# A change to a kernel

A Trainium2 kernel in Tile. Each change is traced through the code before it is run; then its result is given, and at the end why.

## The reference

~~~python
import numpy as np
import jax
import jax.numpy as jnp
def _softmax(x, axis=-1):
    return jax.nn.softmax(x, axis=axis)
def _gelu(x):
    return jax.nn.gelu(x, approximate=True)
def _silu(x):
    return jax.nn.silu(x)
def _sigmoid(x):
    return jax.nn.sigmoid(x)
def _layernorm(x, axis=-1, eps=1e-5):
    m = jnp.mean(x, axis=axis, keepdims=True)
    v = jnp.var(x, axis=axis, keepdims=True)
    return (x - m) / jnp.sqrt(v + eps)
def _scatter_add(tgt, idx, src, axis=0):
    return tgt.at[idx].add(src)
def _segment_sum(src, seg, n):
    return jax.ops.segment_sum(src, seg, n)
kernel_name = 'mk_conv_seq_d2_conv_nhwc256_c2f12c'
def setup_inputs(seed: int = 0):
    np.random.seed(seed)
    _w = jnp.asarray
    def _rec_inputs():
        import jax
        import jax.numpy as jnp
        _gk = jax.random.key(seed)
        x = -0.0002928 + 1 * jax.random.normal(jax.random.fold_in(_gk, 1), (4, 64, 64, 256), jnp.float32)
        return x
    x = _rec_inputs()
    def _L0_conv_setup():
        import jax, jax.numpy as jnp
        import numpy as np
        B, H, W, C = (4, 64, 64, 256)
        CQK, CV = (C // 8, C // 2)
        key = jax.random.key(seed)
        ks = jax.random.split(key, 5)
        s = lambda cin: 1.0 / np.sqrt(cin)
        return {'x': jax.random.normal(ks[0], (B, H, W, C), jnp.float32), 'Wf': jax.random.normal(ks[1], (C, CQK), jnp.float32) * s(C), 'bf': jnp.zeros((CQK,), jnp.float32), 'Wg': jax.random.normal(ks[2], (C, CQK), jnp.float32) * s(C), 'bg': jnp.zeros((CQK,), jnp.float32), 'Wh': jax.random.normal(ks[3], (C, CV), jnp.float32) * s(C), 'bh': jnp.zeros((CV,), jnp.float32), 'Wo': jax.random.normal(ks[4], (CV, C), jnp.float32) * s(CV), 'bo': jnp.zeros((C,), jnp.float32)}
    _L0_conv_all = _L0_conv_setup()
    _L0_conv_in = {k: v for k, v in _L0_conv_all.items() if k in ('Wf', 'bf', 'Wg', 'bg', 'Wh', 'bh', 'Wo', 'bo', )}
    del _L0_conv_all
    def _L1_conv_setup():
        import jax, jax.numpy as jnp
        import numpy as np
        EPS = 1e-05
        def _layer_norm(x, g, b):
            m = jnp.mean(x, axis=-1, keepdims=True)
            v = jnp.var(x, axis=-1, keepdims=True)
            return (x - m) * jax.lax.rsqrt(v + EPS) * g + b
        key = jax.random.key(seed)
        ks = jax.random.split(key, 16)
        B, N, E, H = (2, 64, 256, 8)
        F = 2 * E
        s = 1.0 / np.sqrt(E)
        return {'x_in': jax.random.normal(ks[0], (B, N, N, E), jnp.float32), 'Wq': jax.random.normal(ks[1], (E, E), jnp.float32) * s, 'Wk': jax.random.normal(ks[2], (E, E), jnp.float32) * s, 'Wv1': jax.random.normal(ks[3], (E, E), jnp.float32) * s, 'Wv2': jax.random.normal(ks[4], (E, E), jnp.float32) * s, 'Wo': jax.random.normal(ks[5], (E, E), jnp.float32) * s, 'ln_agg_g': jnp.ones((E,), jnp.float32), 'ln_agg_b': jnp.zeros((E,), jnp.float32), 'W1': jax.random.normal(ks[6], (E, F), jnp.float32) * s, 'b1': jnp.zeros((F,), jnp.float32), 'W2': jax.random.normal(ks[7], (F, E), jnp.float32) * (1.0 / np.sqrt(F)), 'b2': jnp.zeros((E,), jnp.float32), 'ln_out_g': jnp.ones((E,), jnp.float32), 'ln_out_b': jnp.zeros((E,), jnp.float32)}
    _L1_conv_all = _L1_conv_setup()
    _L1_conv_in = {k: v for k, v in _L1_conv_all.items() if k in ('Wq', 'Wk', 'Wv1', 'Wv2', 'Wo', 'ln_agg_g', 'ln_agg_b', 'W1', 'b1', 'W2', 'b2', 'ln_out_g', 'ln_out_b', )}
    del _L1_conv_all
    return {
        "x": x,
        "L0_conv_Wf": _L0_conv_in["Wf"],
        "L0_conv_bf": _L0_conv_in["bf"],
        "L0_conv_Wg": _L0_conv_in["Wg"],
        "L0_conv_bg": _L0_conv_in["bg"],
        "L0_conv_Wh": _L0_conv_in["Wh"],
        "L0_conv_bh": _L0_conv_in["bh"],
        "L0_conv_Wo": _L0_conv_in["Wo"],
        "L0_conv_bo": _L0_conv_in["bo"],
        "L1_conv_Wq": _L1_conv_in["Wq"],
        "L1_conv_Wk": _L1_conv_in["Wk"],
        "L1_conv_Wv1": _L1_conv_in["Wv1"],
        "L1_conv_Wv2": _L1_conv_in["Wv2"],
        "L1_conv_Wo": _L1_conv_in["Wo"],
        "L1_conv_ln_agg_g": _L1_conv_in["ln_agg_g"],
        "L1_conv_ln_agg_b": _L1_conv_in["ln_agg_b"],
        "L1_conv_W1": _L1_conv_in["W1"],
        "L1_conv_b1": _L1_conv_in["b1"],
        "L1_conv_W2": _L1_conv_in["W2"],
        "L1_conv_b2": _L1_conv_in["b2"],
        "L1_conv_ln_out_g": _L1_conv_in["ln_out_g"],
        "L1_conv_ln_out_b": _L1_conv_in["ln_out_b"],
    }
def reference(x, L0_conv_Wf, L0_conv_bf, L0_conv_Wg, L0_conv_bg, L0_conv_Wh, L0_conv_bh, L0_conv_Wo, L0_conv_bo, L1_conv_Wq, L1_conv_Wk, L1_conv_Wv1, L1_conv_Wv2, L1_conv_Wo, L1_conv_ln_agg_g, L1_conv_ln_agg_b, L1_conv_W1, L1_conv_b1, L1_conv_W2, L1_conv_b2, L1_conv_ln_out_g, L1_conv_ln_out_b):
    import jax
    import jax.numpy as jnp
    def _L0_conv_ref(x, Wf, bf, Wg, bg, Wh, bh, Wo, bo):
        import jax, jax.numpy as jnp
        import numpy as np
        B, H, W, C = (4, 64, 64, 256)
        CQK, CV = (C // 8, C // 2)
        b, h, w, c = x.shape
        hw = h * w
        xt = x.reshape(b, hw, c)
        f = xt @ Wf + bf
        g = xt @ Wg + bg
        v = xt @ Wh + bh
        s = jnp.einsum('bqd,bkd->bqk', g, f)
        beta = jax.nn.softmax(s, axis=-1)
        o = jnp.einsum('bqk,bkd->bqd', beta, v)
        o = o @ Wo + bo
        return x + o.reshape(b, h, w, c)
    def _L1_conv_ref(x_in, Wq, Wk, Wv1, Wv2, Wo, ln_agg_g, ln_agg_b, W1, b1, W2, b2, ln_out_g, ln_out_b):
        import jax, jax.numpy as jnp
        import numpy as np
        EPS = 1e-05
        def _layer_norm(x, g, b):
            m = jnp.mean(x, axis=-1, keepdims=True)
            v = jnp.var(x, axis=-1, keepdims=True)
            return (x - m) * jax.lax.rsqrt(v + EPS) * g + b
        B, N, _, E = x_in.shape
        H = 8
        d_k = E // H
        q = (x_in @ Wq).reshape(B, N, N, H, d_k)
        k = (x_in @ Wk).reshape(B, N, N, H, d_k)
        v1 = (x_in @ Wv1).reshape(B, N, N, H, d_k)
        v2 = (x_in @ Wv2).reshape(B, N, N, H, d_k)
        scores = jnp.einsum('bilhd,bljhd->biljh', q, k) / np.sqrt(d_k)
        att = jax.nn.softmax(scores, axis=2)
        out = jnp.einsum('biljh,bilhd,bljhd->bijhd', att, v1, v2)
        attn_out = out.reshape(B, N, N, E) @ Wo
        h = x_in + attn_out
        h = _layer_norm(h, ln_agg_g, ln_agg_b)
        mlp = jax.nn.relu(h @ W1 + b1) @ W2 + b2
        h = mlp + h
        return _layer_norm(h, ln_out_g, ln_out_b)
    def _gn(v, G=32, eps=1e-5):
        B_, H_, W_, C_ = v.shape
        g = v.reshape(B_, H_, W_, G, C_ // G)
        m = jnp.mean(g, axis=(1, 2, 4), keepdims=True)
        s = jnp.var(g, axis=(1, 2, 4), keepdims=True)
        return ((g - m) / jnp.sqrt(s + eps)).reshape(v.shape)
    def _ln_c(v, eps=1e-6):
        m = jnp.mean(v, axis=-1, keepdims=True)
        s = jnp.var(v, axis=-1, keepdims=True)
        return (v - m) / jnp.sqrt(s + eps)
    def _ln_t(v, eps=1e-5):
        m = jnp.mean(v, axis=-1, keepdims=True)
        s = jnp.var(v, axis=-1, keepdims=True)
        return (v - m) / jnp.sqrt(s + eps)
    def _to_tokens(v):
        B_, H_, W_, C_ = v.shape
        return v.reshape(B_, H_ * W_, C_)
    def _from_tokens(t, like):
        return t.reshape(like.shape)
    x = _L0_conv_ref(x, L0_conv_Wf, L0_conv_bf, L0_conv_Wg, L0_conv_bg, L0_conv_Wh, L0_conv_bh, L0_conv_Wo, L0_conv_bo)
    x = _L1_conv_ref(x, L1_conv_Wq, L1_conv_Wk, L1_conv_Wv1, L1_conv_Wv2, L1_conv_Wo, L1_conv_ln_agg_g, L1_conv_ln_agg_b, L1_conv_W1, L1_conv_b1, L1_conv_W2, L1_conv_b2, L1_conv_ln_out_g, L1_conv_ln_out_b)
    return x
~~~

## The kernel

This version passes the check below. Parts that the changes do not touch are left out, as marked.

~~~python
import math
from contextlib import ExitStack
import concourse.bass as bass
import concourse.tile as tile
from concourse import mybir
from concourse.bass import ts
from concourse.masks import make_identity
from concourse._compat import with_exitstack
F32 = mybir.dt.float32
BF16 = mybir.dt.bfloat16
PART = mybir.dt.float32r
AF = mybir.ActivationFunctionType
ALU = mybir.AluOpType
AX = mybir.AxisListType
P = 128
C = 256
CQK = 32
T = 4096
N = 64
D = 32
NPAIR = 4
IG = 8
NIG = N // IG
QB = 512
NQB = T // QB
NP = T // 256
# ... lines 27 to 36 stand in the diff
    A04/1 z0/1 W1/1 R03/1 V1/1 fi/2 S0 z1/1 t1/1 so/1 R06/1 R00/1 c1/1 sa A03/1 R07/1 R02/1 A06/1 A02/1 A00/1
    rr/1 pp/1 W0 R01/1 A07/1 A01/1 fo/1 fa T01/1 R12/1 t0 T00/1 R17/1 h1/-1 sf/1 R13/1 h0/-1 f0/1 ht f1/1 R16/1
    hU A13/1 hT A12/1 A17/1 R11/1 c0 R10/1 m0 V0
""".split()
ORDER0 = """
    A21/2 g1/2 S3/1 W1/1 A27/2 A23/2 A26/2 a1/2 V3/2 A24/2 R32/2 b1/2 m1/2 T20/2 c3/2 t0/1 v2/2 n1/2 R25/2 A25/2
    R33/2 sp0/1 T21/2 A32/2 R34/2 R36/2 R30/2 A33/2 e00/1 u2/2 e01/1 o1/2 R31/2 g2/2 c0/1 R37/2 A34/2 A36/2
    A30/2 A31/2 A37/2 V0/1 R35/2 T30/2 t1/1 R00/1 p1/2 a2/2 b2/2 A35/2 R03/1 T31/2 sf0/1 A00/1 R02/1 g0/1 f0/1
    a0/1 b0/1 R05/1 f1/1 R07/1 A05/1 A03/1 v3/2 R06/1 u3/2 m0/1 S2/1 W2/1 c1/1 v0/1 V1/1 R01/1 A02/1 n0/1 R04/1
    A07/1 A01/1 A04/1 R12/1 u0/1 A06/1 T00/1 sp1/1 T01/1 R13/1 R15/1 R14/1 A13/1 e10/1 e11/1 t2/1 R10/1 A12/1
    R17/1 V2/1 A15/1 A14/1 A10/1 R16/1 R11/1 S0 R22/1 W3/1 g3/2 c2/1 W0 A17/1 R27/1 A11/1 v1/1 R20/1 a3/2 b3/2
    u1/1 o0/1 p0/1 S1 R21/1 T10/1 t3/1 A16/1 T11/1 A20/1 R23/1 A22/1 R24/1 R26/1
""".split()
@with_exitstack
def attention_then_triangle_kernel(
    ctx: ExitStack,
    tc: tile.TileContext,
    x, Wf, bf, Wg, bg, Wh, bh, Wo0, bo,
    Wq, Wk, Wv1, Wv2, Wo1, lag, lab, W1, b1, W2, b2, log_, lob,
    out,
):
    nc = tc.nc
    NB = x.shape[0]
    xf = x.rearrange("b h w c -> b (h w) c")
    outf = out.rearrange("b h w c -> b (h w) c")
    const = ctx.enter_context(tc.tile_pool(name="const", bufs=1))
    big = ctx.enter_context(tc.tile_pool(name="big", bufs=1))
    work = ctx.enter_context(tc.tile_pool(name="work", bufs=2))
    small = ctx.enter_context(tc.tile_pool(name="small", bufs=3))
    dram = ctx.enter_context(tc.tile_pool(name="dram", bufs=2, space=bass.MemoryType.DRAM))
    psA = ctx.enter_context(tc.tile_pool(name="psA", bufs=2, space=bass.MemoryType.PSUM))
    psB = ctx.enter_context(tc.tile_pool(name="psB", bufs=2, space=bass.MemoryType.PSUM))
    psC = ctx.enter_context(tc.tile_pool(name="psC", bufs=2, space=bass.MemoryType.PSUM))
    def pa(name):
        return psA.tile([P, 2, 512], F32, tag="a", name=name)
    def pb(name):
        return psB.tile([P, 512], F32, tag="b", name=name)
    def pc(name):
        return psC.tile([P, 512], F32, tag="c", name=name)
    def ctile(shape, name):
# ... lines 77 to 91 left out
    def fetch(queue, **a):
        if queue is None:
            later.append(lambda: nc.gpsimd.dma_start(**a))
# ... lines 95 to 120 left out
    w1_sb = wload(W1, "w1", 2, 2 * C)
# ... lines 122 to 130 left out
    def add_b2():
        b2_bc = work.tile([P, C], F32, tag="st", name="b2_bc", bufs=3)
# ... lines 133 to 149 left out
        for cc in range(2):
# ... lines 151 to 153 left out
    lims = ctile([P, 2, NB], "lims")
# ... lines 155 to 160 left out
    class Front:
        def alloc(self, name):
            if name == "g":
                self.gT = [big.tile([P, T // 2], PART, tag="v2", name="gT", bufs=4) for _ in range(2)]
            elif name in ("lo", "hi"):
# ... lines 166 to 168 left out
                self.fT.append(big.tile([P, T // 2], PART, name="fT", **where))
                self.v.append(big.tile([P, NKC // 2, P], F32, name="v", **where))
            else:
                if name == "x0":
                    self.yT = []
                self.yT.append(big.tile([P, T], F32, tag="S", name="yT", bufs=2))
# ... lines 175 to 193 left out
    def parts_tile(**where):
        return work.tile([P, 2, 2, P], F32, name="gf", **where)
# ... lines 196 to 207 left out
    def front0(b):
# ... lines 209 to 211 left out
        d = dram.tile([8, P, 2, 2, P], F32, tag="ahgf", name="ahgf", bufs=NB)
        xt = [work.tile([P, 8, C], F32, tag="R", name="xt", bufs=3) for _ in range(3)]
        xt.append(work.tile([P, 8, C], F32, tag="Rp", name="xt"))
# ... lines 215 to 253 left out
    class Ahead:
        def __init__(self):
            shapes = {"x": [C, T], "v": [P, NKC, P], "gf": [8, P, 2, 2, P]}
            self.d = {
                b: {n: dram.tile(sh, F32, tag="ah" + n, name="ah" + n, bufs=NB) for n, sh in shapes.items()}
                for b in range(1, NB)
            }
            self.n = 8 * (NB - 1)
            self.raw, self.xT, self.vp, self.gf, self.t = {}, {}, {}, {}, {}
            self.parts = None
        def bring(self, s):
            t = self.raw[s] = work.tile([P, 2, 4 * C], F32, tag="R", name="xr", bufs=3)
# ... lines 266 to 279 left out
        def load(self, s):
            if s < self.n:
                for cc, (tag, bufs) in enumerate((("hT", 2), ("st", 3))):
                    t = self.xT[s, cc] = work.tile([P, 512], F32, tag=tag, name="xT", bufs=bufs)
# ... lines 284 to 292 left out
        def valued(self, s):
            t = work.tile([P, 4, P], F32, tag="s4", name="va")
# ... lines 295 to 299 left out
        def factored(self, s):
            if self.parts is None:
                self.parts = work.tile([P, 2, 2, 2, P], F32, tag="hid", name="gf", bufs=1)
            self.t[s] = self.parts[:, s % 2]
# ... lines 304 to 311 left out
                F.alloc("g")
            if step == 28:
                F.alloc("lo")
                nc.sync.dma_start(out=F.v[0], in_=d["v"][:, 0:16, :])
            if step == 29:
                F.alloc("x0")
            if 29 <= step < 31:
                half = ts(step - 29, T // 2)
                nc.sync.dma_start(out=F.yT[0][:, half], in_=d["x"][0:P, half])
            if step == 32:
                F.alloc("hi")
                for r in range(4):
                    spread_f(F, r, d["gf"], 1)
                nc.sync.dma_start(out=F.v[1], in_=d["v"][:, 16:32, :])
                F.alloc("x1")
                nc.sync.dma_start(out=F.yT[1], in_=d["x"][P : 2 * P, :])
        def spread(self, F, b, step):
            d = self.d[b]["gf"]
            if 24 <= step < 28:
                for half in range(2):
                    spread_g(F, step - 24, d, half)
            if 28 <= step < 30:
                for r in (0, 1) if step == 28 else (2, 3):
                    spread_f(F, r, d, 0)
    def v1_half(ps, ys, m):
        for n in range(4):
            for cc in range(2):
                nc.tensor.matmul(
                    ps[:, ts(n, P)], ys[cc][:, ts(n, P)], wv1_sb[:, cc, ts(m, P)],
                    start=(cc == 0), stop=(cc == 1),
                )
    def store_v1(io, q, m, st, queue=nc.sync):
        queue.dma_start(
            out=io["v1"][ts(q, 512), ts(m, P)].rearrange("(n p) c -> p n c", p=P),
            in_=st.rearrange("p (n c) -> p n c", n=4),
        )
    class Late:
        def __init__(self, L):
            self.L, self.io, self.q = L, L.io, None
            self.ps, self.stored, self.fetched, self.room = {}, 0, 0, False
# ... lines 352 to 358 stand in the diff
            self.used = 0
        def made(self, q):
            self.used += 1
            if self.used == 2 and q + 1 < NQB:
                self.load(q + 1)
        def word(self, w, q):
            if not 0 <= q < NQB:
                return
            if w == "m":
                ps = self.ps[w, q] = pb("v2p")
                for cc in range(2):
                    nc.tensor.matmul(ps, wv2_sb[:, cc, ts(1, P)], self.y[cc], start=(cc == 0), stop=(cc == 1))
                self.made(q)
            elif w == "o":
                ps = self.ps[w, q] = pb("v1p")
                v1_half(ps, self.y, 1)
                self.made(q)
            else:
                st = work.tile([P, 512], F32, tag="sx", name="sx", bufs=1)
                if w == "n":
                    nc.scalar.copy(st, self.ps.pop(("m", q)))
                    nc.sync.dma_start(
                        out=self.io["v2"][ts(q, 8), ts(1, P), :].rearrange("l c j -> c l j"),
                        in_=st.rearrange("p (l j) -> p l j", j=N),
                    )
                    self.stored = q + 1
                    self.fetch()
                else:
                    nc.scalar.copy(st, self.ps.pop(("o", q)))
                    store_v1(self.io, q, 1, st)
        def fetch(self):
            if self.room and self.fetched < self.stored:
                self.L.fetch_rows(2, 8 * self.fetched, 8 * self.stored)
                self.fetched = self.stored
    def layer0(b, F, safe, rest, ahead):
        yT, gT, fT = F.yT, F.gT, F.fT
        late = b == 0
        io = {n: dram.tile([C, T], F32, tag=n, name=n) for n in ("k", "y")}
        io["q"] = dram.tile([C, 2, N, 32], F32, tag="q", name="q")
        io["v2"] = dram.tile([N, C, N], F32, tag="v2", name="v2d")
        io["v1"] = dram.tile([T, C], F32, tag="v1", name="v1d")
        io["yt"] = dram.tile([T, C], F32, tag="yt", name="yt")
# ... lines 401 to 405 left out
        def max_row(mx):
# ... lines 407 to 413 left out
            row = work.tile([P, QB], BF16, tag="attP", name="row")
# ... lines 415 to 427 left out
        def score(g, r):
# ... lines 429 to 441 left out
            if r == 0:
                e[g] = work.tile([P, 4, QB], F32, tag="k8", name="e")
# ... lines 444 to 448 left out
        def values(g, ahead):
            qb, k = divmod(g, 8)
            tt, n = divmod(k, 4)
            if k == 0:
                o_ps[qb] = pc("o")
                esum[qb] = work.tile([P, 4, QB], F32, tag="Rp", name="esum")
# ... lines 455 to 466 left out
            if k == 7:
                halves = esum[qb]
                nc.vector.tensor_tensor(halves[:, 0:2], halves[:, 0:2], halves[:, 2:4], ALU.add)
                if qb == last:
                    nc.vector.tensor_tensor(halves[:, 2], halves[:, 0], halves[:, 1], ALU.add)
                    return
                part = parts_of[qb] = work.tile([P, 2, QB], PART, tag="hid", name="part", bufs=1)
# ... lines 474 to 476 left out
        def norm(qb):
            den, part = pb("den") if qb < last else pa("den")[:, 0, :], esum.pop(qb)[:, 2, :]
            if qb < last:
# ... lines 480 to 484 left out
            rec = work.tile([P, QB], F32, tag="es", name="rec0")
            nc.vector.reciprocal(rec, den)
            oT[qb] = work.tile([P, QB], F32, tag="hT", name="oT")
            nc.vector.tensor_tensor(oT[qb], o_ps.pop(qb), rec, ALU.mult)
            ends[qb] = ((den, ALU.min), (part, ALU.max))
        def bounds(qb):
            for j, (t, op) in enumerate(ends.pop(qb)):
                if not safe:
                    c0 = 256 + 2 * qb + j
                    nc.vector.tensor_reduce(dens[:, c0 : c0 + 1], t, AX.X, op)
        def y(qb, cc):
            return yT[cc][:, ts(qb, QB)] if qb < last else stage[2][:, 2 + cc, :]
# ... lines 497 to 506 left out
        def turn_y(qb, **where):
            t = work.tile([P, 16, 2, 32], F32, name="yr", **where)
            for cc in range(2):
                rows = y(qb, cc).rearrange("p (k t) -> p k t", t=32)
                for k in range(4):
                    nc.vector.transpose(t[:, ts(k, 4), cc, :], rows[:, ts(k, 4), :])
            def kept():
                for r in range(4):
                    nc.sync.dma_start(
                        out=io["yt"][ts(qb, QB), ts(r, 64)].rearrange("(k t) c -> t k c", t=32),
                        in_=t[ts(r, 32)].rearrange("t k h c -> t k (h c)"),
                    )
            return kept
        def staged(st):
            return work.tile([P, 512], F32, tag="st", name="st", bufs=3) if st is None else st
        def proj(qb, name, m, ps=None, st=None, queue=nc.sync):
# ... lines 523 to 546 left out
        def proj1_half(qb, st=None, queue=nc.sync):
# ... lines 548 to 551 left out
        def proj1(qb, m, ps=None, st=None, queue=nc.sync):
# ... lines 553 to 563 left out
                in_=st.rearrange("p (n c) -> p n c", n=2),
            )
        def proj_qk(qk, st):
            ys = [y(last, cc) for cc in range(2)]
            halves = [[t.rearrange("p (i o l) -> p o i l", o=2, l=32)[:, lh] for t in ys] for lh in range(2)]
            ps = [pb("projq"), pb("projk"), pb("projq")]
            def two_halves(ps, w, cols, moving):
                for cc in range(2):
                    for lh in range(2):
                        nc.tensor.matmul(
                            ps[ts(lh, 64), :], w[:, cc, cols[lh]], moving[lh][cc], start=(cc == 0), stop=(cc == 1)
                        )
            one, two = slice(0, 64), slice(64, 128)
            two_halves(ps[0][:, 0:256], wq_sb, (one, one), halves)
            two_halves(ps[1], wk_sb, (two, one), (ys, ys))
            nc.scalar.mul(qk[0][:, 1792:2048], ps[0][:, 0:256], scale1)
            nc.scalar.copy(qk[1][64:128, 1536:2048], ps[1][64:128, :])
            two_halves(ps[2][:, 0:256], wq_sb, (two, two), halves)
            nc.scalar.copy(st[0:64, 0, :], ps[1][0:64, :])
            nc.scalar.dma_start(out=io["k"][64:128, ts(last, QB)], in_=st[0:64, 0, :])
            nc.scalar.mul(st[:, 1, 0:256], ps[2][:, 0:256], scale1)
            for lh in range(2):
                nc.scalar.dma_start(
                    out=io["q"][64:128, lh, ts(last, 8), :].rearrange("c i l -> c (i l)"),
                    in_=st[ts(lh, 64), 1, 0:256],
                )
        parts = [
            [norm, bounds],
            [output],
            [lambda qb: proj(qb, "q", 0)],
            [lambda qb: proj(qb, "k", 0), lambda qb: proj(qb, "v2", 0)],
            [lambda qb: proj1(qb, 0)],
            [lambda qb: proj1(qb, 1), lambda qb: proj(qb, "q", 1)],
            [lambda qb: proj(qb, "k", 1)],
            [lambda qb: proj(qb, "v2", 1)],
        ]
        if late:
            parts[3] = [lambda qb: proj(qb, "k", 0)]
            parts[4] = [lambda qb: proj(qb, "v2", 0)]
            parts[5] = [proj1_half]
# ... lines 604 to 610 stand in the diff
        for g in range(8 * NQB):
            qb, k = divmod(g, 8)
            if b == 0 and not safe:
                for load in later[3 * g : 3 * g + 3]:
                    load()
                if g == 6:
                    fold_bias()
                if g == 20:
                    add_b2()
            if safe and k == 0 and qb + 1 < NQB:
                mx, todo = pieces(qb + 1)
                for qc, t in todo:
                    max_piece(qc, t, mx)
                row[qb + 1] = max_row(mx)
            values(g, g + 1 < 8 * NQB)
            if qb > 0 and not (qb == last and k >= 6 + late):
                for part in parts[k]:
                    part(qb - 1)
            if late and g % 2 == 0 and 0 <= g // 2 - 2 < ahead.n:
                ahead.bring(g // 2 - 2)
# ... lines 631 to 643 stand in the diff
                L.fetch_v1(0)
                L.fetch_v1(1)
            if qb == last and k == 5:
                if b > 0:
                    rest.load(NP * (b - 1))
                L.fetch_qk(0, True)
        L.fetch_v2(0, 0)
        old, t0 = b > 0, NP * (b - 1)
        stage = [work.tile([P, 4, QB], F32, tag="R", name="stage", bufs=3) for _ in range(3)]
        norm(last)
        if late:
            for s in range(2):
                ahead.load(s)
        if old:
            for n in range(2):
                rest.heads(t0, n, psum=pc)
        proj(last - 1, "k", 1, None, stage[0][:, 0, :])
        output(last)
        if not late:
            proj(last - 1, "v2", 1, None, stage[0][:, 1, :])
        proj_qk(L.qk[0], stage[0][:, 2:4, :])
        if old:
            rest.stats_a(t0)
            rest.roots(0, 2)
            rest.polish(0, 2, nc.gpsimd)
        bounds(last)
        if turned_ahead(b):
            L.owed = turn_y(last, tag="k8")
        proj(last, "v2", 0, None, stage[1][:, 0, :], nc.scalar)
        L.fetch_v2(0, 1)
        mps = {}
        def score(u):
            L.scores(0, u)
            L.take_scores()
        def values1(m):
            proj1(last, m, None, stage[1][:, 1 + m, :], nc.scalar)
        def hidden(h):
            if old:
                for fc in (2 * h, 2 * h + 1):
                    mps[fc] = rest.hidden(t0, fc)
                for fc in (2 * h, 2 * h + 1):
                    rest.rectify(t0, fc, mps[fc])
        score(0)
        if old:
            rest.affine_a(t0)
        if late:
            proj1_half(last, stage[1][:, 1, :], nc.scalar)
# ... lines 691 to 693 left out
        if old:
            rest.turn(t0)
            rest.load(t0 + 1)
            rest.normed(t0)
            (rest.carried if b == NB - 1 else rest.carried_off)(t0)
# ... lines 699 to 703 left out
        proj(last, "q", 1, None, stage[1][:, 3, :], nc.scalar)
        L.sums(0)
        proj(last, "k", 1, None, None, nc.scalar)
# ... lines 707 to 710 left out
        if not late:
            proj(last, "v2", 1, None, None, nc.scalar)
        if old:
            for n in range(2):
                rest.heads(t0 + 1, n)
            rest.load(t0 + 2)
# ... lines 717 to 719 left out
    class Layer1:
# ... lines 721 to 727 left out
        def fetch_qk(self, pair, first=False):
            io, rows = self.io, ts(pair, 64)
            qk = self.qk[pair] = [big.tile([P, 2048], F32, tag="qk", name=name, bufs=2) for name in ("q", "k")]
            n = 56 if first else 64
# ... lines 732 to 755 left out
        def scores(self, pair, u):
# ... lines 757 to 761 left out
            sp = pa("sp").rearrange("p o (l i) -> p o l i", i=N)
            for n in range(8):
                for h in range(2):
                    for lh in range(2):
                        rows = slice(64 * lh + 32 * h, 64 * lh + 32 * h + 32)
                        nc.tensor.matmul(
                            sp[ts(h, 64), lh, n, :], k[rows, u * 8 + n, :], q[rows, u * 8 + n, :],
                            start=True, stop=True,
                        )
            self.sp = (pair, u, sp)
        def take_scores(self, *halves):
            pair, u, sp = self.sp
            for lh in halves or (0, 1):
                l0 = lh * 32 + u * 8
                nc.scalar.activation(
                    self.S[pair][:, :, l0 : l0 + 8].rearrange("p i l -> p l i"), sp[:, lh],
# ... lines 778 to 794 left out
        def weights(self, step):
            rows, rec = self.rec.pop(step)
            e = self.e[step] = work.tile([P, IG, N], F32, tag="es", name="es")
# ... lines 798 to 814 left out
        def copy_weights(self, step):
            att, k = self.att[step][0], self.npool(step)
            attP = work.tile([P, 3, N], F32, tag="attP", name="attP")
            nc.scalar.copy(attP[:, 0:k, :], att.rearrange("p n (h j) -> p (n h) j", h=2)[:, 8 - k : 8, :])
            self.att[step] = (att, attP)
        def fetch_v1(self, step):
# ... lines 821 to 823 left out
            self.v1[step] = work.tile([P, 4, 2 * D], F32, tag="v1c", name="v1c")
# ... lines 825 to 828 left out
        def stationary(self, step):
            w, v1 = wsel[step % 2], self.v1.pop(step)
            for i2 in range(2):
                half = slice(64 * i2, 64 * i2 + 64)
                for h in range(2):
                    c0 = 32 * h + 8 * i2
                    nc.scalar.copy(
                        w[half, :, :, c0 : c0 + 8], v1[half, :, ts(h, D)].rearrange("p n (c d) -> p n c d", d=8)
# ... lines 837 to 840 left out
        def product(self, step, m):
            n, h = divmod(m, 2)
            att, attP = self.att[step]
            k = self.npool(step)
            if m >= 8 - k:
                R = work.tile([P, D, N], F32, tag="Rp", name="Rp")
                eng, src = nc.gpsimd, attP[:, m - 8 + k, :]
            else:
                R = work.tile([P, D, N], F32, tag="R", name="R", bufs=3)
                eng, src = nc.vector, att[:, n, ts(h, 64)]
            v2 = self.v2[step // NIG]
            eng.tensor_tensor(R, src.unsqueeze(1).to_broadcast([P, D, N]), v2[h], ALU.mult)
            self.R[step, m] = R
        def accumulate(self, step, m):
            n, h = divmod(m, 2)
            accs, begun = self.acc[step], self.begun[step]
            if accs[n // 2] is None:
                accs[n // 2] = pa("acc")
            acc, w, R = accs[n // 2], wsel[step % 2], self.R.pop((step, m))
            for c in range(4):
                nc.tensor.matmul(
                    acc[32 * c : 32 * c + 32, n % 2, :], w[:, n, c, 16 * h : 16 * h + 32],
                    R[:, ts(c, 8), :].rearrange("p d j -> p (d j)"),
                    start=n not in begun, stop=n in begun,
                )
            begun.add(n)
        def take(self, step, np):
            if step not in self.ao:
                self.ao[step] = work.tile([P, 4, 8, N], F32, tag="k8", name="ao")
            nc.scalar.copy(
                self.ao[step][:, ts(np, 2)].rearrange("p k d j -> p k (d j)"), self.acc[step][np]
            )
        def store(self, step):
            pair, ig = divmod(step, NIG)
            ao = self.ao.pop(step)
            for d in range(8):
                r0 = pair * 64 + d * 8
                nc.sync.dma_start(
                    out=self.aT[r0 : r0 + 8, :, ts(ig, 4), :].rearrange("r o n j -> (r o) n j"),
# ... lines 880 to 886 stand in the diff
            self.A, self.yt, self.htp = {}, {}, {}
            self.h, self.hT, self.hT2, self.hid, self.z, self.zp, self.hps = {}, {}, {}, {}, {}, {}, {}
            self.mv = self.rs = None
            self.raw, self.both, self.settled = {}, {}, {}
        def put_off(self, tt, part, src):
            b, t = divmod(tt, NP)
            if b not in self.raw:
                self.raw[b] = dram.tile([NP, P, 2, 2, C], F32, tag="raw", name="raw")
            nc.sync.dma_start(out=self.raw[b][t][:, part], in_=src)
        def carried_off(self, tt):
            self.put_off(tt, 0, self.h.pop(tt))
        def summed_off(self, tt):
            self.put_off(tt, 1, self.z.pop(tt))
        def recall(self, tt):
            b, t = divmod(tt, NP)
            self.both[tt] = work.tile([P, 2, 2, C], F32, tag="R", name="hz", bufs=3)
            nc.sync.dma_start(out=self.both[tt], in_=self.raw[b][t])
        def settle(self, tt):
            both = self.both.pop(tt)
            h, z = both[:, 0], both[:, 1]
            nc.vector.tensor_tensor(h, h, lag_bc.unsqueeze(1).to_broadcast([P, 2, C]), ALU.mult)
            nc.vector.tensor_tensor(h, h, lb2_bc.unsqueeze(1).to_broadcast([P, 2, C]), ALU.add)
            nc.vector.tensor_tensor(z, z, h, ALU.add)
            self.z[tt] = z
            self.stats(z, 2)
            self.settled[tt] = self.mv
            self.mv = None
        def rooted(self, tt):
            self.mv = self.settled.pop(tt)
            self.roots(2, 4)
            self.settled[tt], self.mv = (self.mv, self.rs), None
        def polished(self, tt):
            self.mv, self.rs = self.settled.pop(tt)
            self.polish(2, 4, nc.vector)
            self.settled[tt] = self.rn
        def scaled(self, tt):
            self.rn = self.settled.pop(tt)
            self.affine(self.z[tt], self.z[tt], 2)
        def load(self, tt, far=False):
            b, t = divmod(tt, NP)
            if b >= len(self.ios):
                return
            io = self.ios[b]
            if far:
                tag = ("v2", "S", "qk")[t % 3]
                both = big.tile([P, 2, 2, 256], F32, tag=tag, name="A", bufs=4 if tag == "v2" else 2)
# ... lines 933 to 939 stand in the diff
            src = io["yt"][ts(t, 256)] if turned_ahead(b) else io["y"][:, ts(t, 256)]
            nc.sync.dma_start(out=yt, in_=src.rearrange("(n p) c -> p n c", p=P))
            self.A[tt], self.yt[tt] = A, yt
        def heads(self, tt, n, psum=pb, new=None):
            if n == 0 if new is None else new:
                self.hps[tt] = psum("hp").rearrange("p (n c) -> p n c", n=2)
            hp = self.hps[tt]
            A = self.A[tt]
            for cc in range(2):
                nc.tensor.matmul(
                    hp[:, n, :], A[:, cc, ts(n, 2), :].rearrange("p i j -> p (i j)"), wo1_sb[:, cc, :],
                    start=(cc == 0), stop=(cc == 1 and turned_ahead(tt // NP)),
                )
            if not turned_ahead(tt // NP):
                for cc in range(2):
                    nc.tensor.matmul(
                        hp[:, n, ts(cc, P)], self.yt[tt][:, cc, ts(n, P)], ident, start=False, stop=(cc == 1),
                        is_transpose=True,
                    )
        def add_y(self, tt):
            hp, yt = self.hps[tt], self.yt.pop(tt)
            if not turned_ahead(tt // NP):
                return
            for n in range(2):
                own = hp[:, n, :].rearrange("p (h r c) -> p h r c", h=2, r=4)
                nc.vector.tensor_tensor(own, own, yt[:, n, :].rearrange("p (r h c) -> p h r c", h=2, r=4), ALU.add)
        def stats(self, src, k, ns=range(2)):
            if self.mv is None:
                self.mv = small.tile([P, 4, 2], F32, tag="mv", name="mv")
            for n in ns:
                st = small.tile([P, 6], F32, tag="st", name="st")
                nc.vector.bn_stats(st, src[:, n, :])
                nc.vector.bn_aggr(self.mv[:, k + n, :], st)
        def stats_a(self, tt):
            self.add_y(tt)
            self.stats(self.hps[tt], 0)
        def stats_o(self, tt):
            z = self.z.get(tt)
            if z is not None:
                nc.vector.tensor_tensor(z, self.zp.pop(tt), z, ALU.add)
# ... lines 980 to 995 left out
        def polish(self, k0, k1, eng, scale=1.0, back=None):
            mv, rs = self.mv[:, k0:k1], self.rs[:, k0:k1]
            t = small.tile([P, 2, 4], F32, tag="nt", name="nt")
            t0, t1 = t[:, 0, k0:k1], t[:, 1, k0:k1]
            if eng is nc.vector:
                self.rn = small.tile([P, 2, 4], F32, tag="rn", name="rn")
                r, nb = self.rn[:, 0, k0:k1], self.rn[:, 1, k0:k1]
                eng.scalar_tensor_tensor(t0, mv[:, :, 1], LN_EPS, rs, ALU.add, ALU.mult)
                eng.scalar_tensor_tensor(t1, t0, -0.5, rs, ALU.mult, ALU.mult)
                eng.scalar_tensor_tensor(r, t1, 1.5, rs, ALU.add, ALU.mult)
# ... lines 1006 to 1008 left out
            eng.tensor_scalar(t0, mv[:, :, 1], LN_EPS / scale, -0.5 * scale, ALU.add, ALU.mult)
            eng.tensor_tensor(t1, rs, rs, ALU.mult)
            eng.tensor_tensor(t1, t0, t1, ALU.mult)
            eng.tensor_scalar(t1, t1, 1.5, None, ALU.add)
            self.rn = small.tile([P, 2, 4], F32, tag="rn", name="rn")
            r, nb = self.rn[:, 0, k0:k1], self.rn[:, 1, k0:k1]
            eng.tensor_tensor(r, t1, rs, ALU.mult)
# ... lines 1016 to 1027 left out
        def affine_a(self, tt, far=False):
            if tt not in self.h:
                tag = "A" if far and tt % 2 else "h"
                self.h[tt] = work.tile([P, 2, C], F32, tag=tag, name="h", bufs=1)
            self.affine(self.h[tt], self.hps.pop(tt), 0)
        def affine_o(self, tt):
            src = self.zp.pop(tt, None) if tt in self.hT2 else self.z[tt]
            if tt not in self.z:
                self.z[tt] = work.tile([P, 2, C], F32, tag="s4", name="z")
# ... lines 1037 to 1043 left out
        def turned(self, tt, shift, **where):
            t = work.tile([P, 2, 256], F32, name="hT", **where)
# ... lines 1046 to 1051 left out
        def normed(self, tt):
            self.hT[tt] = self.turned(tt, lab_sb, tag="hT")
# ... lines 1054 to 1056 left out
        def residue(self, tt):
            h = self.h.pop(tt)
            z = self.z[tt] = work.tile([P, 2, C], F32, tag=("s4", "es")[tt % 2], name="z")
            nc.vector.tensor_tensor(z, h, lag_bc.unsqueeze(1).to_broadcast([P, 2, C]), ALU.mult)
            nc.vector.tensor_tensor(z, z, lb2_bc.unsqueeze(1).to_broadcast([P, 2, C]), ALU.add)
        def hidden(self, tt, fc, wide=False):
# ... lines 1063 to 1066 left out
            for cc in range(2):
                nc.tensor.matmul(
                    self.mp[:, fc % 2, :], w1_sb[:, cc, ts(fc, P)], self.hT[tt][:, cc, :],
# ... lines 1070 to 1072 left out
        def rectify(self, tt, fc, mp):
            if tt not in self.hid:
                self.hid[tt] = work.tile([P, 4, 256], F32, tag="hid", name="hid", bufs=1)
            nc.scalar.activation(
                self.hid[tt][:, fc, :], mp[:, fc % 2, :], AF.Relu, bias=b1_sb[:, fc : fc + 1]
            )
        def outputs(self, tt, n, apart=None, new=None):
# ... lines 1080 to 1084 left out
            for fc in range(4):
                nc.tensor.matmul(
                    zp[:, n, :], self.hid[tt][:, fc, ts(n, P)], w2_sb[:, fc, :],
# ... lines 1088 to 1095 left out
        def finish(self, tt, eng=nc.gpsimd):
            z = self.z.pop(tt)
            b, t = divmod(tt, NP)
# ... lines 1099 to 1101 left out
        def alone(self, t0, t1):
# ... lines 1103 to 1109 left out
            self.stats_a(t0 + 1)
            normed(0, 2)
            self.affine_a(t0 + 1, True)
            for tt in range(t0, t1 - 1):
                more = tt + 2 < t1
                if more:
# ... lines 1116 to 1119 left out
                    if tt + 5 < t1:
                        self.load(tt + 5, True)
                if tt > t0:
# ... lines 1123 to 1125 left out
                if tt == t0:
# ... lines 1127 to 1131 left out
                if tt > t0:
                    self.finish(tt - 1, V)
# ... lines 1134 to 1139 left out
            self.finish(t1 - 2, V)
            tt = t1 - 1
# ... lines 1142 to 1149 left out
            def closed(n, known):
# ... lines 1151 to 1155 left out
                nc.sync.dma_start(out=outf[tt // NP, tt % NP * 256 + n * P :][0:P, :], in_=z[:, n])
            known = []
            for n in range(2):
                self.mv = None
                known.append(summed(n))
            for n in range(2):
                closed(n, known[n])
    def step_words(L, fetched, stored, spread, late=None):
        made, taken, sps = {}, {}, {}
        def do(w, step, m):
            if not 0 <= step < NSTEP:
                return
            if w == "R":
                if step not in made:
                    made[step] = 0
                    L.begin(step)
                L.product(step, m)
                made[step] += 1
                if made[step] == 4:
                    spread(step)
                if made[step] == 8:
                    if step == 1:
                        L.fetch_v2(1)
                    if step == NIG - 1 and late is not None:
                        L.fetch_v2(2, 2)
                        late.room = True
                        late.fetch()
                    elif step in (NIG - 1, 2 * NIG - 1):
                        L.fetch_v2((step + 1) // NIG + 1)
                    fetched(step + 1)
            elif w == "A":
                L.accumulate(step, m)
            elif w == "T":
                L.take(step, m)
                taken[step] = taken.get(step, 0) + 1
                if taken[step] == 2:
                    L.store(step)
                    stored(step)
            elif step == 0:
                return
            elif w == "S":
                L.sums(step)
            elif w == "W":
                L.weights(step)
            elif w == "V":
                L.stationary(step)
                L.fetch_v1(step + 2)
            elif w == "t":
                L.turn_weights(step)
            elif w == "c":
                L.copy_weights(step)
        def scores(j):
            if 0 <= j < 12:
                L.scores(1 + j // 4, j % 4)
                sps[j] = L.sp
                if j % 4 == 3 and j // 4 + 2 < NPAIR:
                    L.fetch_qk(j // 4 + 2)
        def take_scores(j, half):
            if 0 <= j < 12:
                L.sp = sps[j]
                L.take_scores(half)
        L.fetch_v1(2)
        return do, scores, take_scores
# ... lines 1219 to 1222 left out
    def first_layer1(L, ahead, F):
# ... lines 1224 to 1248 left out
        for period in range(NSTEP // 4 + 3):
            if period == 1:
                L.owed()
            for word, late in words_of(ORDER0):
                i, last = period - late, int(word[-1])
                if word[0:2] == "sp":
                    if 2 * i + last > 0:
                        scores(2 * i + last)
                elif word[0] == "e":
                    if 2 * i + int(word[1]) > 0:
                        take_scores(2 * i + int(word[1]), last)
                elif word[0:2] == "sf":
                    if i == 0:
                        scores(0)
                elif word[0] == "f":
                    if i == 0:
                        take_scores(0, last)
                elif word[0] in "RATSWVtc":
                    step_word(word[0], 4 * i + int(word[1]), last)
                elif word[0] in "mnop":
                    if 0 <= i < 4:
                        own.word(word[0], 2 * i + last)
                elif 0 <= i < 4 and int(word[1]) < 2:
                    front_word(word[0], 2 * i + int(word[1]), last)
                elif 4 <= i < 8:
                    front_word(word[0], 4 * i - 8 + int(word[1]), last)
        ahead.fetch(F, 1, NSTEP)
    def next_layer1(b, L, rest, ahead, F):
        own = b == NB - 1
        t0 = NP * (b - 1)
        n2, n1, n0 = NP, NP + own, NP + 2 * own
# ... lines 1280 to 1284 left out
        def load(q, far=False):
            if q < NP or 24 + (q - NP) // 2 in stored:
                rest.load(t0 + q, far)
            else:
                held.append((q, far))
        def was_stored(step):
            stored.add(step)
            if own and step == 26:
                held.extend((NP + q, True) for q in (2, 3, 4))
# ... lines 1294 to 1300 left out
        def of_piece(word, q):
            tt = t0 + q
            first, second = 1 <= q < n1, 0 <= q < n2
            if word in ("h0", "h1"):
# ... lines 1305 to 1310 left out
            elif word == "sa" and first:
# ... lines 1312 to 1315 left out
                else:
                    junk = work.tile([P, 2, C], F32, tag="sx", name="junk", bufs=1)
                    rest.sums_of(rest.hps[tt], junk, rest.mv, 0)
            elif word == "so" and second:
                z = rest.z[tt] = work.tile([P, 2, C], F32, tag="s4", name="z")
# ... lines 1321 to 1325 left out
            elif word == "rr" and second and (own or q + 1 < n1):
# ... lines 1327 to 1329 left out
            elif word == "pp" and second and (own or q + 1 < n1):
# ... lines 1331 to 1337 left out
            elif word == "fa" and first:
                rest.rn = rn[q - 1]
                rest.affine_a(tt)
            elif word == "fo" and second and own:
                rest.rn = rn[q]
                rest.affine_o(tt)
            elif word == "ht" and first:
                rest.turn(tt)
            elif word == "hT" and first:
                rest.normed(tt)
            elif word == "hU" and first:
                (rest.carried if own else rest.carried_off)(tt)
            elif word in ("m0", "m1") and first:
                n = int(word[1])
                mps[q][n] = [rest.hidden(tt, fc) for fc in (2 * n, 2 * n + 1)]
            elif word in ("r0", "r1") and first:
# ... lines 1354 to 1356 left out
            elif word in ("z0", "z1") and second:
# ... lines 1358 to 1360 left out
            elif word == "fi" and second:
                (rest.finish if own else rest.summed_off)(tt)
# ... lines 1363 to 1367 left out
        for period in range(NP + 4):
            if period == 1:
                L.owed()
            for word, late in words_of(ORDER_LAST if own else ORDER):
                i = period - late
                if own and i == 0 and word in ("A05", "A04"):
                    for m in (4, 5) if word == "A04" else ():
                        step_word("A", 0, m)
                elif word[0] in "RATSWVtc":
                    step_word(word[0], 2 * i + int(word[1]), int(word[-1]))
                elif word in ("sp", "sf"):
                    if (i == 0) == (word == "sf"):
                        scores(i)
                elif word in ("e0", "e1", "f0", "f1"):
# ... lines 1382 to 1388 left out
    def run(safe):
        rest, ahead = Tokens(), Ahead()
        with tc.manual_schedule():
            F = front0(0)
            for b in range(NB):
                L = layer0(b, F, safe, rest, ahead)
                F = Front() if b + 1 < NB else None
                if F is None:
                    rest.ios.append(L.io)
# ... lines 1398 to 1401 left out
                if F is not None:
                    rest.ios.append(L.io)
            rest.alone(NP * (NB - 1), NP * NB)
    run(safe=False)
    lim = small.tile([P, 2], F32, tag="lim", name="lim", bufs=1)
    limits(NB - 1)
# ... lines 1408 to 1425 left out
def kernel(**inputs):
# ... lines 1427 to 1433 left out
    for name in _INS:
        a = _np.ascontiguousarray(inputs[name])
        arrays[f"in_{name}_dram"] = a
        args.append(nc.dram_tensor(f"in_{name}_dram", a.shape, _mybir.dt.from_np(a.dtype), kind="ExternalInput").ap())
    for i, (shape, dtype) in enumerate(_OUTS):
        dt = _mybir.dt.from_np(_np.dtype(dtype))
        args.append(nc.dram_tensor(f"out_{i}_dram", shape, dt, kind="ExternalOutput").ap())
# ... lines 1441 to 1445 left out
~~~

## The check

Each version is built for the chip and then run in the instruction-level simulator with its race detector on. The run must end, and the outputs must be finite and agree with the reference within bounds. A version can fail by a data race, a semaphore race, a deadlock, NaN or inf, wrong values, a read of memory that it has not written, or a refusal by the build. The simulator fills memory that was never written with NaN and refuses most reads of bytes that still belong to an earlier tile. Tile gives a tile its slot at its first write; tiles of one tag take their slots in the order in which the code first writes them, while other ready work may be reordered; a deadlock over slots is found when the kernel is built. The race detector takes semaphore waits and drains, with what follows from them, as order. Queue order serves between TensorE's matmuls and transposes, except in the row-tile case below; on another engine it does not order a compute instruction's write after an earlier compute instruction's read, whatever the distance. It also counts as data races, when nothing orders them, two engines on one PSUM bank and 32-partition quadrant, reads included; two matmuls from different row tiles of one tiling mode into one bank and quadrant; and two Pool instructions in which different Q7 cores both read or both write the same 16 partitions, the cores being counted from each operand's start partition. A wait on an engine's compute instruction covers its earlier compute instructions. Most reads of SBUF or PSUM bytes last written under another tensor's name are refused, padding included.

## Change 1, to the kernel above

~~~diff
--- before.py
+++ after.py
@@ -27,10 +27,10 @@
 NKC = T // P
 LN_EPS = 1e-5
 ORDER = """
-    sa R11/2 A13/2 A10/2 A11/2 T01/2 R12/2 sp/1 r0/1 e0/1 e1/1 t0/1 m1/1 R14/2 A12/2 A17/2 fo A14/2 R00/1 V0/1
-    R16/2 T10/2 r1/1 A16/2 c0/1 S1/1 W1/1 rr/1 R07/1 R15/2 A00/1 A15/2 z1/1 R01/1 T11/2 z0/1 pp/1 t1/1 R03/1
-    A01/1 R02/1 so/1 fa A07/1 A03/1 c1/1 R06/1 A02/1 ht hT S0 hU T00/1 fi/1 R05/1 h1/-1 V1/1 h0/-1 m0 R04/1
-    R13/1 W0 sf/1 R10/1 A04/1 A06/1 A05/1 f0/1 R17/1 f1/1
+    R03/2 R06/2 t1/2 h0 m0/1 R04/2 c1/2 A03/2 A07/2 R16/2 A04/2 A06/2 R12/2 R10/2 T00/2 fi/2 W0/1 sf/2 R17/2
+    T01/2 A10/2 A12/2 t0/1 R11/2 r0/1 fo/2 R13/2 R15/2 f1/2 h1 m1/1 f0/2 A11/2 c0/1 A16/2 V0/1 R14/2 r1/1 A13/2
+    A15/2 R00/1 A17/2 T10/2 A14/2 sp/1 R02/1 sa R05/1 e0/1 R01/1 z0/1 rr/1 T11/2 z1/1 pp/1 e1/1 so/1 A00/1 A05/1
+    R07/1 W1/1 A02/1 A01/1 fa S1 ht V1/1 S0 hU hT
 """.split()
 ORDER_LAST = """
     r0/1 A10/2 A11/2 m1/1 R14/2 R05/1 S1/1 R15/2 T10/2 sp/1 A14/2 A16/2 r1/1 e0/1 e1/1 A15/2 A05/1 T11/2 R04/1
@@ -352,7 +352,7 @@
             self.load(0)
         def load(self, q):
             self.y = []
-            for cc, tag, bufs in ((0, "A", 1), (1, "yc", 2)):
+            for cc, tag, bufs in ((0, "A", 1), (1, "yc", 1)):
                 t = work.tile([P, 512], F32, tag=tag, name="yb", bufs=bufs)
                 nc.sync.dma_start(out=t, in_=self.io["y"][ts(cc, P), ts(q, 512)])
                 self.y.append(t)
@@ -604,7 +604,7 @@
             parts[6] = [lambda qb: proj(qb, "q", 1)]
             parts[7] = [lambda qb: proj(qb, "k", 1)]
         if turned_ahead(b):
-            parts[5].append(lambda qb: turn_y(qb, tag="hid", bufs=1)())
+            parts[6].append(lambda qb: turn_y(qb, tag="hid", bufs=1)())
         last = NQB - 1
         for r in range(4):
             score(0, r)
@@ -631,13 +631,14 @@
             if late and g % 2 == 1 and 0 <= g // 2 - 3 < ahead.n:
                 ahead.turn(g // 2 - 3)
             if b > 1:
-                for t in range(2):
+                first = 3 * qb if qb < 2 else 2 + 2 * qb
+                for t in range(3 if qb < 2 else 2 if qb < last else 0):
                     for do, at in (
-                        (rest.recall, t), (rest.settle, 3 + t), (rest.rooted, 4 + t), (rest.polished, 5 + t),
-                        (rest.scaled, 6 + t), (rest.finish, 7),
+                        (rest.recall, t), (rest.settle, 2 + t + t // 2), (rest.rooted, 3 + t + t // 2),
+                        (rest.polished, 4 + t + t // 2), (rest.scaled, 5 + t + t // 2), (rest.finish, 7),
                     ):
-                        if k == at:
-                            do(NP * (b - 2) + 2 * qb + t)
+                        if k == min(at, 7):
+                            do(NP * (b - 2) + first + t)
             if g == 1 and b > 0 and not safe:
                 limits(b - 1)
             if qb == last and k == 3:
@@ -880,7 +881,7 @@
                     in_=ao.rearrange("(x d) k e j -> d x k e j", d=8)[d, :, :, d, :],
                 )
     def turned_ahead(b):
-        return b != NB - 2
+        return b == NB - 1
     class Tokens:
         def __init__(self):
             self.ios = []
@@ -933,7 +934,7 @@
                 A, yt = both[:, 0].rearrange("p c (i j) -> p c i j", j=N), both[:, 1]
             else:
                 A = work.tile([P, 2, 4, N], F32, tag="A", name="A", bufs=1)
-                yt = work.tile([P, 2, 256], F32, tag="yc", name="yt", bufs=2)
+                yt = work.tile([P, 2, 256], F32, tag="yc", name="yt", bufs=1)
             for c in range(2):
                 for o in range(2):
                     nc.sync.dma_start(out=A[:, c, o : 4 : 2, :], in_=io["a"][ts(c, P), o, ts(t, 2), :])
~~~

### Trace

1. The hunks, in order.
 - `ORDER` is a new permutation with new lags. It touches PSUM tags a/b/c and work tags R, Rp, attP, es and hT, in `next_layer1` for b=1,2.
 - `Late.load`: tag "yc" goes from 2 bufs to 1.
 - `turn_y(...)` moves from `parts[5]` to `parts[6]`. It uses tag "hid" and writes `io["yt"]`.
 - The recall schedule for b>1 changes from 2 tokens per qb to 3,3,2,2,2,2,2,0, on tag "R".
 - `turned_ahead` changes from b != NB-2 to b == NB-1, so with NB=4 from {0,1,3} to {3}.
 - `Tokens.load`: "yc" goes from 2 to 1.

2. `ORDER`, one even step 2i.
 - Period i: `S0`. Period i+1: `W0/1`, `t0/1`, `c0/1`, `V0/1`, `R00 R02 R05 R01`, `A00 A05`, `R07`, `A02 A01`. Period i+2: `R03 R06 R04`, `A03 A07 A04 A06`, `T00`, `T01`.
 - Each product follows its weights, and each A follows its R and `V0`.
 - Odd step: `W1/1` and `V1/1` in period i+1; `t1/2`, `c1/2`, the R1x and A1x words, `T10` and `T11` in period i+2.
 - Does `V0/1` overwrite `wsel[0]` too early? In period i+2 the last reader, `A06/2`, stands before `V0/1`. `A14/2` likewise stands before `V1/1`.

3. The two psA slots. `A00` and `A05` take both. `T00` and `T01` give them back before `A10` and `A16`. At period 2, `sf/2` takes the slot that `T00` freed, and `f1` and `f0` precede `A16`, which needs it. `T10` frees a slot for `sp/1`. `T11` and `e1/1` come before the next `A00` and `A05`. No trip needs a third slot among these words. `hidden`, `turn` and `outputs` have their allocations left out.

4. Are scores ready for `sums`? Pair 1 uses j=0..3, and j=3 comes at period 4 with `e0/1` and `e1/1` before `S1` and `S0` of steps 9 and 8. Pairs 2 and 3 finish likewise at periods 8 and 12. For tokens, `h0`, `h1`, `sa`, `rr/1`, `pp/1`, `fa`, `ht`, `hU`, `hT` run in that order. `fa` uses `rn[q - 1]`, made by `pp/1` in the same period. The last `fi/2`, q=15, runs at period 17 of 20.

5. "yc" with one slot. In `Late`, both halves of `y` are read by the m and o matmuls, and `made` loads q+1 only after the second word. Tag "A" has the same readers and already one slot. For untransposed batches, `heads` reads `A` and `yt` in the same calls. Could the turned batch stall, where `yt` is read later, by `add_y`? In `ORDER_LAST`, `h0/-1` of q=16 comes in period 15 and `sa` in period 16. If the next near load follows `h0`, it waits for `add_y`, which needs only the earlier load and `hps`. Only the store behind `T11/2` is visibly queued between them, and its `ao` slot is not needed again before `sa`. No cycle appears, though the call of `load` is left out.

6. Recall with three tokens. Token t=0: recall 0, settle 2, rooted 3, polished 4, scaled 5, finish 7. Token t=1: 1, 3, 4, 5, 6, 7. Token t=2: recall 2, settle 5, rooted 6, then polished min(7,7), scaled min(8,7) and finish 7, in list order.
 - Indices: qb=0 covers 0-2, qb=1 covers 3-5, qb=2 starts at 2+4=6, qb=6 covers 14-15, and qb=7 does none. All 16 are met once.
 - Three "R" slots hold three tiles, all finished at k=7, before the next qb recalls and before `stage` takes the tag.
 - At k=5, `polished` of t=1 may leave `self.mv` set, so that t=2 writes its statistics into that tile. The printed readers of the old values, `roots` and `polish` for t=1, were already issued, and Tile tracks that write after read.

7. `turned_ahead`. Batches 0, 1 and 2 now load `io["y"]` and transpose it inside `heads`, which b=2 already did. `Late` reads `io["y"]` for b=0 over all q, so that batch is stored. The store for b=1 lies in lines 497-506, left out. `L.owed()` was already called for b=2 without an assignment from `turn_y`, so a default must exist.

8. `turn_y` now sits in `parts[6]`, and only for b=3. Who calls `parts[6]`, and for which qb?
 - The call is `if qb > 0 and not (qb == last and k >= 6 + late): for part in parts[k]: part(qb - 1)`.
 - For b=3, `late = b == 0` is False, so the limit is 6.
 - First trip: qb=1, k=6 calls `turn_y(0)` and rows 0-511 of `io["yt"]` are written.
 - Middle: qb=4, k=6 calls `turn_y(3)`.
 - Last: qb=7, k=6 gives `qb == last and 6 >= 6`, so the whole list is skipped. `turn_y(6)` is not called there. In `parts[5]`, at k=5, it was called.

9. Is the skipped work made up after the loop?
 - The printed tail repeats the old contents of the skipped lists: `proj(last - 1, "k", 1, ...)` and `proj(last - 1, "v2", 1, ...)`.
 - For the transposition it has only `L.owed = turn_y(last, tag="k8")`, which is qb=7.
 - No hunk adds `turn_y(last - 1)`. The unprinted tail lines are unchanged from a version in which the call at k=5 had already done it.
 - So rows 6·512=3072 to 3583 of batch 3's `io["yt"]` have no writer.

10. Who reads them? `load` for b=3 takes `io["yt"][ts(t, 256)]`. With t=12 the rows are 3072-3327, with t=13 they are 3328-3583, and both are wholly unwritten. `alone` loads these as far tiles, and `add_y` then adds `yt` into `hp`. No earlier values can lie there either. The bytes are the simulator's NaN filling.

11. Weighing. The reordering, the slot counts and the recall arithmetic close on the printed lines. The omitted `turn_y(6)` is certain on every schedule, because Python's own condition drops it when the kernel is traced. The forecast is a read of never-written DRAM at token 12 of batch 3. If the simulator lets that DMA pass, the same bytes surface as NaN in `add_y` and the layer norm, so E is the near alternative. A refusal earlier, from a hidden PSUM allocation, is only possible.

Verdict before the run: it reads memory that it has not written, or goes out of bounds (chance of passing: 4 in 100).

### Result

The version produced NaN or inf.

~~~text
NonfiniteError: yt_19505 has 65536 nan elements, 100%
~~~

## Trying a fix

Steps 8 to 10 found it: `turn_y(6)` is never called for batch 3. The 65536 elements are 128 x 2 x 256, exactly one `io["yt"]` load of 256 rows, and 100% fits t=12 or t=13. That `yt_19505` names the DRAM tile is likely.

~~~diff
--- before.py
+++ after.py
@@ -646,4 +646,6 @@
                 L.fetch_v1(1)
             if qb == last and k == 5:
+                if turned_ahead(b):
+                    turn_y(last - 1, tag="hid", bufs=1)()
                 if b > 0:
                     rest.load(NP * (b - 1))
~~~

The new call writes rows 3072 to 3583 of batch 3, so all eight blocks of `io["yt"]` get a writer. It stands after `parts[5]`, where the passing version made the same call, so the slot in "hid" is free there. The move to `parts[6]` stays for the other blocks. What remains is a second fault hidden by the NaN, such as the single "yc" slot or the left-out store of `io["y"]` for batch 1. Chance of passing: 88 in 100.

The patched version passed the check.

The pass confirms that the missing turn of block 6 was the fault. The patch cures it: the rows now get their writer, and no order is added beyond what that needs. It gives up the later slot for this block alone, which turns at k=5 as before the change. The printed tail, after `norm(last)`, is another possible place. The other hunks passed only together, none was tested alone, and the patched version was not run on a chip.

## Why change 1 failed

A call in `parts[k]` serves block `qb - 1` and runs at the last qb only where k is below `6 + late`, which is 6 for batch 3. That limit comes from `if qb > 0 and not (qb == last and k >= 6 + late)`; whatever it drops, the tail or another call has to supply. Before the change, `turn_y` stood in `parts[5]`, below the limit. By the code a chip would be harmed too: `add_y` adds whatever that DRAM holds into the output of two tokens (not run).

The trace in hindsight. The cause was right, but the form was not: step 11 ranks a read of never-written DRAM first, and the run reported NaN, which that step kept as the near alternative. Steps 8 and 9 decided it, by running the condition at qb=7, k=6 and finding only the turn of qb=7 in the printed tail.

Steps 3, 5 and 7 rested partly on left-out lines. The patched version has the same `ORDER`, slot counts and `turned_ahead`, and its pass closes them for the simulator. No second fault showed.

To carry over. When a call moves to another slot of a lagged schedule, evaluate the skip condition at the last trip for the new slot, and check that the tail or another call makes up every call that it drops.
